# A change to a kernel

A Trainium2 kernel in Tile. Each change is traced through the code before it is run; then its result is given, and at the end why.

## The inputs

From the reference program:

~~~python
kernel_name = 'mk_sandwich_d4_jaxref_r8_0198a7'
~~~

The reference program's inputs, by name, type and shape:

~~~text
L0_attn_x: float32 [8, 256, 128]
L0_attn_w_q: float32 [128, 1024]
L0_attn_w_k: float32 [128, 1024]
L0_attn_w_v: float32 [128, 2048]
L0_attn_w_a: float32 [128, 16]
L0_attn_w_b: float32 [128, 16]
L0_attn_w_g: float32 [128, 2048]
L0_attn_w_out: float32 [2048, 128]
L0_attn_A_log: float32 [16]
L0_attn_dt_bias: float32 [16]
L0_attn_conv_q: float32 [1024, 4]
L0_attn_conv_k: float32 [1024, 4]
L0_attn_conv_v: float32 [2048, 4]
L0_attn_norm_w: float32 [128]
L0_ffn_wqkv: float32 [2, 128, 1536]
L0_ffn_q_scale: float32 [2, 64]
L0_ffn_k_scale: float32 [2, 64]
L0_ffn_wo: float32 [2, 512, 128]
L0_ffn_ln_g: float32 [2, 128]
L0_ffn_ln_b: float32 [2, 128]
L0_ffn_w1: float32 [2, 128, 682]
L0_ffn_b1: float32 [2, 682]
L0_ffn_w2: float32 [2, 341, 128]
L0_ffn_b2: float32 [2, 128]
L1_attn_W1_q: float32 [64, 256]
L1_attn_W2_q: float32 [64, 256]
L1_attn_W1_k: float32 [64, 128]
L1_attn_W2_k: float32 [64, 128]
L1_attn_Wv: float32 [128, 128]
L1_attn_bv: float32 [128]
L1_attn_Wo: float32 [128, 128]
L1_attn_bo: float32 [128]
L1_ffn_w1_w: float32 [512, 128]
L1_ffn_w1_s: float32 [512]
L1_ffn_w2_w: float32 [512, 128]
L1_ffn_w2_s: float32 [512]
L1_ffn_h1_w: float32 [512, 512]
L1_ffn_h1_s: float32 [512]
L1_ffn_h2_w: float32 [512, 512]
L1_ffn_h2_s: float32 [512]
L1_ffn_w3_w: float32 [128, 512]
L1_ffn_w3_s: float32 [128]
L2_attn_Wq: float32 [128, 1024]
L2_attn_Wk: float32 [128, 1024]
L2_attn_Wv: float32 [128, 1024]
L2_attn_Wo: float32 [1024, 128]
L2_ffn_gate_W: float32 [128, 8]
L2_ffn_gate_b: float32 [8]
L2_ffn_expert_W: float32 [8, 128, 128]
L2_ffn_expert_b: float32 [8, 128]
L3_attn_ln1_w: float32 [128]
L3_attn_ln1_b: float32 [128]
L3_attn_ln2_w: float32 [128]
L3_attn_ln2_b: float32 [128]
L3_attn_m1_W_in: float32 [512, 128]
L3_attn_m1_conv_w: float32 [256, 4]
L3_attn_m1_conv_b: float32 [256]
L3_attn_m1_W_xp: float32 [136, 256]
L3_attn_m1_W_dt: float32 [256, 8]
L3_attn_m1_dt_b: float32 [256]
L3_attn_m1_A_log: float32 [256, 64]
L3_attn_m1_D: float32 [256]
L3_attn_m1_W_out: float32 [128, 256]
L3_attn_m2_W_in: float32 [512, 128]
L3_attn_m2_conv_w: float32 [256, 4]
L3_attn_m2_conv_b: float32 [256]
L3_attn_m2_W_xp: float32 [136, 256]
L3_attn_m2_W_dt: float32 [256, 8]
L3_attn_m2_dt_b: float32 [256]
L3_attn_m2_A_log: float32 [256, 64]
L3_attn_m2_D: float32 [256]
L3_attn_m2_W_out: float32 [128, 256]
L3_ffn_w_gate: int32 [384, 128]
L3_ffn_w_up: int32 [384, 128]
L3_ffn_w_down: int32 [128, 384]
~~~

## The kernel

This version passes the check below. Parts that the changes do not touch are left out, as marked.

~~~python
from contextlib import ExitStack
import numpy as np
import concourse.bass as bass
import concourse.tile as tile
from concourse import mybir
F32 = mybir.dt.float32
BF16 = mybir.dt.bfloat16
I32 = mybir.dt.int32
AF = mybir.ActivationFunctionType
ALU = mybir.AluOpType
AX = mybir.AxisListType
PSUM = bass.MemoryType.PSUM
P = 128
NB = 8
L = 256
NT = NB * L // P
D = 128
EPS = 1e-5
NEG = -1e30
LEVELS = (1, 2, 4, 8, 16, 32)
# ... lines 21 to 33 left out
def shape_constants():
    i = np.arange(P)
    row, col = i[:, None], i[None, :]
    c = {
        "ident": (row == col),
        "flip": (row + col == P - 1),
        "ones": np.ones((P, P)),
        "upto": (row <= col),
# ... lines 42 to 47 left out
    c["levels"] = np.stack(
# ... lines 49 to 52 left out
    c["band"] = np.stack([np.where((key <= q) & (key >= q - 64), 0.0, NEG) for q, key in ((row, col), (P + row, own))], 1)
    half = np.arange(0, 64, 2, dtype=np.float32)
    inv = (1.0 / np.float32(10000.0) ** (half / np.float32(64))).astype(np.float32)
    t = np.arange(L, dtype=np.float32)
    fr = (t[:, None] * inv[None, :]).astype(np.float32)
    fr = np.concatenate([fr, fr], 1)
    base = (half + np.float32(0.4 * 64)) / np.float32(1.4 * 64)
    power = (t - L // 2) / np.float32(32)
    sc = (base[None, :] ** power[:, None]).astype(np.float32)
    sc = np.concatenate([sc, sc], 1)
    cos, sin = np.cos(fr), np.sin(fr)
# ... lines 64 to 71 stand in the diff
    o = {"x": a["L0_attn_x"].reshape(NT, P, D)}
    perm = (np.arange(8).reshape(2, 4).T.reshape(1, 8) + 8 * np.arange(2)[:, None]).reshape(-1)
    perm = (perm[:, None] * 64 + np.arange(64)[None, :]).reshape(-1)
    q, k, v = a["L0_attn_w_q"][:, perm], a["L0_attn_w_k"][:, perm], a["L0_attn_w_v"]
    cq, ck, cv = a["L0_attn_conv_q"][perm].T, a["L0_attn_conv_k"][perm].T, a["L0_attn_conv_v"].T
    o["l0a_w"] = np.stack([np.concatenate([q[:, h * 512:][:, :512], k[:, h * 512:][:, :512], v[:, h * 1024:][:, :1024]], 1) for h in range(2)])
    o["l0a_conv"] = np.stack([np.concatenate([cq[:, h * 512:][:, :512], ck[:, h * 512:][:, :512], cv[:, h * 1024:][:, :1024]], 1) for h in range(2)])
    o["l0a_wab"] = np.concatenate([a["L0_attn_w_a"], a["L0_attn_w_b"]], 1)
    o["l0a_wg"] = a["L0_attn_w_g"]
    o["l0a_wout"] = a["L0_attn_w_out"].reshape(16, P, D)
    o["l0a_alog"] = a["L0_attn_A_log"]
    o["l0a_dtb"] = a["L0_attn_dt_bias"]
    o["l0a_norm"] = a["L0_attn_norm_w"].reshape(P, 1)
    o["l0f_wqkv"] = a["L0_ffn_wqkv"]
    o["l0f_qs"] = np.stack([a["L0_ffn_q_scale"], a["L0_ffn_k_scale"]], 1)
    o["l0f_wo"] = a["L0_ffn_wo"].reshape(2, 4, P, D).transpose(0, 2, 1, 3)
    o["l0f_lng"], o["l0f_lnb"] = a["L0_ffn_ln_g"].T, a["L0_ffn_ln_b"].T
    pad = [(0, 0)] * 2
    w1 = a["L0_ffn_w1"].reshape(2, D, 2, 341)
    o["l0f_w1"] = np.pad(w1, pad + [(0, 0), (0, 43)]).reshape(2, D, 768)
    b1 = np.pad(a["L0_ffn_b1"].reshape(2, 2, 341), pad + [(0, 43)])
    o["l0f_b1"] = b1.reshape(2, 6, P).transpose(2, 0, 1)
    o["l0f_w2"] = np.pad(a["L0_ffn_w2"], [(0, 0), (0, 43), (0, 0)]).reshape(2, 3, P, D).transpose(0, 2, 1, 3)
    o["l0f_b2"] = a["L0_ffn_b2"].reshape(1, 2, D)
    k1, k2 = (a[f"L1_attn_W{n}_k"].reshape(16, 4, D)[:, ::-1].reshape(64, D) for n in "12")
    q1, q2 = a["L1_attn_W1_q"], a["L1_attn_W2_q"]
# ... lines 98 to 104 stand in the diff
    o["l1f_s"] = np.stack([a[f"L1_ffn_{n}_s"].reshape(4, P) for n in ("w1", "w2", "h1", "h2")]).transpose(2, 0, 1)
    o["l1f_s3"] = a["L1_ffn_w3_s"]
    o["l2a_w"] = np.stack([a[f"L2_attn_W{n}"] for n in "qkv"], 1)
    o["l2a_wo"] = a["L2_attn_Wo"].reshape(8, P, D).transpose(1, 0, 2)
    o["l2f_gw"] = a["L2_ffn_gate_W"]
    o["l2f_gb"] = a["L2_ffn_gate_b"]
    o["l2f_w"] = a["L2_ffn_expert_W"].transpose(1, 0, 2)
    o["l2f_b"] = a["L2_ffn_expert_b"].reshape(1, 8 * D)
    o["l3a_ln"] = np.stack([a[f"L3_attn_ln{n}"] for n in ("1_w", "1_b", "2_w", "2_b")])
    for m in ("m1", "m2"):
        p = f"L3_attn_{m}_"
        o[f"l3a_{m}_win"] = a[p + "W_in"].T
        dt, B, C = np.split(a[p + "W_xp"], (8, 72))
        o[f"l3a_{m}_wxp"] = np.concatenate([B, C, dt]).T.reshape(2, P, 136).transpose(1, 0, 2)
        o[f"l3a_{m}_wdt"] = np.concatenate([a[p + "W_dt"].T, a[p + "dt_b"][None, :]], 0)
        o[f"l3a_{m}_conv"] = a[p + "conv_w"].T
        o[f"l3a_{m}_wout"] = a[p + "W_out"].T.reshape(2, P, D).transpose(1, 0, 2)
        o[f"l3a_{m}_alog"] = a[p + "A_log"].reshape(2, P, 64).transpose(1, 0, 2)
        cols = [a[p + n][:, None] for n in ("conv_b", "dt_b", "D")]
        o[f"l3a_{m}_cols"] = np.concatenate(cols, 1).reshape(2, P, 3).transpose(1, 0, 2)
    o["l3f_w"] = np.stack([a["L3_ffn_w_gate"].T, a["L3_ffn_w_up"].T], 1)
    o["l3f_wd"] = a["L3_ffn_w_down"].T.reshape(3, P, D).transpose(1, 0, 2)
    return {k: np.ascontiguousarray(v) for k, v in o.items()}
class Ctx:
    def __init__(self, tc, I, es):
        self.tc, self.nc, self.I = tc, tc.nc, I
        self.const = es.enter_context(tc.tile_pool(name="const", bufs=1))
        self.small = es.enter_context(tc.tile_pool(name="small", bufs=4))
        self.turn = 0
    def load(self, name, shape, pool=None, ap=None, dtype=F32, bcast=False, eng=None):
        pool = pool or self.const
        t = pool.tile(shape, dtype, name="w_" + name)
        ap = self.I[name] if ap is None else ap
        if bcast:
            ap = ap.partition_broadcast(P)
        (eng or self.nc.sync).dma_start(out=t, in_=ap)
        return t
    def evac(self, out, in_, eng=None):
        if eng is None:
            self.turn ^= 1
            eng = "sv"[self.turn]
        if eng == "s":
            self.nc.scalar.copy(out, in_)
        else:
            self.nc.vector.tensor_copy(out, in_)
    def rsqrt(self, out, in_, bias, scale=1.0):
        self.nc.scalar.activation(out, in_, AF.Sqrt, bias=bias, scale=scale)
        self.nc.vector.reciprocal(out, out)
# ... lines 153 to 163 left out
    def norm_steps(self, dst, src, n):
        nc = self.nc
        st = self.small.tile([P, n, 6], F32, name="ln_st")
        mv = self.small.tile([P, n, 2], F32, name="ln_mv")
        rs = self.small.tile([P, n], F32, name="ln_rs")
        for i in range(n):
            nc.vector.bn_stats(out=st[:, i, :], in_=src[:, i, :])
            nc.vector.bn_aggr(out=mv[:, i, :], in_=st[:, i, :])
        yield
        nc.gpsimd.tensor_scalar(rs, mv[:, :, 1], EPS, None, ALU.add)
        nc.gpsimd.tensor_tensor(rs, rs, self.mhalf.to_broadcast([P, n]), ALU.pow)
        for i in range(4):
            yield
        nc.vector.scalar_tensor_tensor(mv[:, :, 0], mv[:, :, 0], -1.0, rs, ALU.mult, ALU.mult)
        for i in range(n):
            nc.scalar.activation(dst[:, i, :], src[:, i, :], AF.Identity, bias=mv[:, i, 0:1], scale=rs[:, i:i + 1])
        yield
    def add_normed(self, pool, y, i0, n):
        t = pool.tile([P, n, D], F32, name="yn")
        self.layernorm(t, y, n)
        xs = self.x[:, i0:i0 + n, :]
        self.nc.gpsimd.tensor_tensor(xs, xs, t, ALU.add)
    def normed_T(self, pool, psum, dst, off, keep=None, tag="a", xtag=None):
        nc = self.nc
        if off:
            nc.gpsimd.memset(dst[:, :, 0:off], 0.0)
        for g in range(NT // 4):
            xn = keep[:, 4 * g:4 * g + 4, :] if keep is not None else pool.tile([P, 4, D], F32, name="xn", tag=xtag or "xn")
            self.layernorm(xn, self.x[:, 4 * g:4 * g + 4, :], 4)
            self.transposed(psum, dst[:, 2 * g:2 * g + 2, off:off + L], xn, tag)
    def transposed(self, psum, dst, src, tag="a"):
        ps = psum.tile([P, 512], F32, name="ps_t", tag=tag)
# ... lines 196 to 203 left out
        nc.scalar.activation(u, u, AF.Exp, scale=-1.0)
# ... lines 205 to 208 left out
def over(ap, n, axis):
    a = ap.unsqueeze(axis)
    s = list(a.shape)
    s[axis] = n
    return a.to_broadcast(s)
def l0_attn(k):
    nc, I, x = k.nc, k.I, k.x
    R2, H4, C2 = range(2), range(4), range(2)
    HALF = (slice(0, 64), slice(64, 128))
    with ExitStack() as es:
        w = es.enter_context(k.tc.tile_pool(name="l0a_w", bufs=1))
        raw = es.enter_context(k.tc.tile_pool(name="l0a_raw", bufs=1))
        s1 = es.enter_context(k.tc.tile_pool(name="l0a_s1", bufs=1))
        s2 = es.enter_context(k.tc.tile_pool(name="l0a_s2", bufs=2))
        s3 = es.enter_context(k.tc.tile_pool(name="l0a_s3", bufs=3))
        psum = es.enter_context(k.tc.tile_pool(name="l0a_ps", bufs=2, space=PSUM))
        psum2 = es.enter_context(k.tc.tile_pool(name="l0a_ps2", bufs=3, space=PSUM))
        def pa():
            return psum.tile([P, 512], F32, name="ps_a", tag="a")
        def pb():
            return psum2.tile([P, 2, 512], F32, name="ps_b", tag="b")
        after = k.load("c_after", [P, P], w)
        causal, ident16 = w.tile([P, P], BF16, name="causal"), w.tile([P, P], BF16, name="ident16")
# ... lines 232 to 242 left out
        def weights(h):
            for j in range(4):
                sl = slice(j * 512, (j + 1) * 512)
                wr = raw.tile([P, 512], F32, name="wr")
                nc.sync.dma_start(out=wr, in_=I["l0a_w"][h, :, sl])
                for tap in range(4):
                    cv = raw.tile([P, 512], F32, name="cv", bufs=2)
                    nc.scalar.dma_start(out=cv, in_=I["l0a_conv"][h, tap, sl].partition_broadcast(P))
                    nc.vector.tensor_tensor(wk[h][:, tap, sl], wr, cv, ALU.mult)
            nc.sync.dma_start(out=wg[h], in_=I["l0a_wg"][:, h * 1024:(h + 1) * 1024])
            nc.sync.dma_start(out=wo[h], in_=I["l0a_wout"][8 * h:8 * h + 8].rearrange("h p d -> p h d"))
            nc.vector.tensor_scalar(wo[h], wo[h], norm_w, None, ALU.mult)
        xT = s1.tile([P, NB, 3 + L], F32, name="xT")
        k.normed_T(s2, psum, xT, 3, xtag="gU")
# ... lines 257 to 260 left out
        ps = pa()
# ... lines 262 to 264 left out
        ps3 = ps.rearrange("p (i c) -> p i c", c=32)
# ... lines 266 to 273 left out
        ps = pa()
# ... lines 275 to 291 left out
        def prepare(h2, b, c, o):
# ... lines 293 to 296 left out
            for j in range(4):
# ... lines 298 to 303 left out
                dst = qkf if j < 2 else vf
                nc.scalar.activation(dst[:, (j % 2) * 512:(j % 2 + 1) * 512], ps, AF.Silu)
            var = s1.tile([P, 5, 8, 64], F32, name="var")
            sq = var[:, 0:2].rearrange("p a h d -> p (a h d)")
# ... lines 308 to 330 left out
            T = s2.tile([P, 4, 3, P], F32, name="T")
# ... lines 332 to 380 left out
        def inverses(os, Yf):
            XY, Z = {}, {}
            for n in range(len(LEVELS)):
# ... lines 384 to 400 left out
                for c in C2:
                    X, Y = XY[c][:, 0], XY[c][:, 1]
# ... lines 403 to 509 left out
def in_turns(tasks, width):
    done, live, todo = set(), [], list(tasks)
    while live or todo:
        while len(live) < width:
            at = next((i for i, (_, after, _) in enumerate(todo) if done.issuperset(after)), None)
            if at is None:
                break
            name, _, steps = todo.pop(at)
            live.append((name, steps))
        for task in list(live):
            if next(task[1], task) is task:
                live.remove(task)
                done.add(task[0])
def l0_ffn(k):
    nc = k.nc
    HALF = (slice(0, 64), slice(64, 128))
    H4, R2 = range(4), range(2)
    with ExitStack() as es:
        s1 = es.enter_context(k.tc.tile_pool(name="l0f_s1", bufs=1))
        s2 = es.enter_context(k.tc.tile_pool(name="l0f_s2", bufs=2))
        s3 = es.enter_context(k.tc.tile_pool(name="l0f_s3", bufs=3))
        psum = es.enter_context(k.tc.tile_pool(name="l0f_ps", bufs=4, space=PSUM))
        def pb():
            return psum.tile([P, 2, 512], F32, name="ps_b", tag="b")
# ... lines 534 to 536 left out
        band, ident16 = s1.tile([P, 2, P], BF16, name="band16"), s1.tile([P, P], BF16, name="ident16")
        nc.vector.tensor_copy(band, k.band)
        nc.vector.tensor_copy(ident16, k.ident)
        Vs = [s1.tile([P, 3, 8, 65], F32, name=f"V{j}") for j in range(3)]
# ... lines 541 to 549 left out
        Ts = {}
# ... lines 551 to 553 left out
        def turned(g):
# ... lines 555 to 558 left out
            ps3 = ps[:, 0, :].rearrange("p (b t) -> p b t", t=L)
            nc.scalar.copy(hT[0:64, 2 * g:2 * g + 2, 0:L], ps3[0:64])
            nc.scalar.copy(hT[64:128, 2 * g:2 * g + 2, 1:L + 1], ps3[64:128])
        def values(l, b):
            w, V = k.l0f[l], Vs[(NB * l + b) % 3]
            ps = pb()
            for c in R2:
                nc.tensor.matmul(ps[:, c, :], hT[:, b, c * P:(c + 1) * P], w["wqkv"][:, 1024:1536], start=True, stop=True)
            yield
            nc.scalar.copy(V[:, 0:2, :, 0:64].rearrange("p c h d -> p (c h) d"), ps.rearrange("p c (h d) -> p (c h) d", d=64))
            yield
            for c in R2:
                nc.gpsimd.tensor_copy(V[HALF[1 - c], 2, :, 0:64], V[HALF[1 - c], c, :, 0:64])
        def queries(l, b, c):
# ... lines 573 to 577 left out
            heads = "p a (h d) -> p (a h) d"
            sq = s2.tile([P, 16, 64], F32, name="sq", tag="t2")
            nc.scalar.activation(sq.rearrange("p h d -> p (h d)"), ps.rearrange("p a c -> p (a c)"), AF.Square)
            yield
            rn = s3.tile([P, 16], F32, name="rn")
# ... lines 583 to 602 left out
            if c == 0:
                Ts[b] = s3.tile([P, 2, 4, 2, P], F32, name="T")
            yield
            nc.scalar.copy(Ts[b][:, :, :, c, :].rearrange("p a h t -> p (a h) t"), ps.rearrange("p a (h t) -> p (a h) t", t=P))
        def attend(l, b, c):
            w, T, V = k.l0f[l], Ts[b], Vs[(NB * l + b) % 3]
# ... lines 609 to 611 left out
            for p in H4:
                for hf in R2:
                    for r in R2:
                        rows = HALF[r]
# ... lines 616 to 634 left out
            pT = s2.tile([P, 2, 4, P], F32, name="pT")
# ... lines 636 to 657 left out
            oT = s2.tile([P, 4, P], F32, name="oT")
# ... lines 659 to 665 left out
        def feed_forward(l, g):
            w, i0 = k.l0f[l], 4 * g
# ... lines 668 to 695 left out
            for t in H4:
                o = slice(t * D, (t + 1) * D)
                nc.tensor.matmul(ps[:, 0, o], k.ones[0:1, :], k.l0f_b2[:, l, :], start=True, stop=False)
# ... lines 699 to 701 left out
            ys = y[:, i0:i0 + 4, :]
            nc.vector.tensor_tensor(ys, ps[:, 0, :].rearrange("p (i d) -> p i d", d=D), ys, ALU.add)
            if l:
                yn = s2.tile([P, 4, D], F32, name="yn", tag="h")
                yield from k.norm_steps(yn, ys, 4)
                xs = k.x[:, i0:i0 + 4, :]
                nc.gpsimd.tensor_tensor(xs, xs, yn, ALU.add)
        tasks = []
        for l in range(2):
            for g in range(4):
                if l == 0:
                    tasks.append(((0, "n", g), (), first(g)))
                tasks.append(((l, "t", g), ((l - 1, "f", g) if l else (l, "n", g),), turned(g)))
                for b in (2 * g, 2 * g + 1):
                    n = NB * l + b - 3
                    room = [(n // NB, "a", n % NB, c) for c in R2 if n >= 0]
                    tasks.append(((l, "v", b), [(l, "t", g)] + room, values(l, b)))
                    for c in R2:
                        tasks.append(((l, "q", b, c), [(l, "t", g)] + room + [(l, "q", b, 0)] * c, queries(l, b, c)))
                    for c in R2:
                        tasks.append(((l, "a", b, c), [(l, "v", b)] + [(l, "q", b, j) for j in range(c + 1)], attend(l, b, c)))
                tasks.append(((l, "f", g), [(l, "a", b, c) for b in (2 * g, 2 * g + 1) for c in R2], feed_forward(l, g)))
# ... lines 724 to 824 stand in the diff
    k.l1f_s3 = k.load("l1f_s3", [P, D], pool, bcast=True)
def l1_ffn(k):
    nc = k.nc
    with ExitStack() as es:
        s1 = es.enter_context(k.tc.tile_pool(name="l1f_s1", bufs=1))
        s2 = es.enter_context(k.tc.tile_pool(name="l1f_s2", bufs=2))
        psum = es.enter_context(k.tc.tile_pool(name="l1f_ps", bufs=8, space=PSUM))
        def pa():
            return psum.tile([P, 512], F32, name="ps_a", tag="a")
        xT = s1.tile([P, NB, L], F32, name="xT")
        k.normed_T(s2, psum, xT, 0)
        s = k.l1f_s
        for blk in range(4):
            rhs = xT[:, 2 * blk:2 * blk + 2, :]
            h = s2.tile([P, 4, 512], F32, name="h0")
            for oc in range(4):
                p1, p2 = pa(), pa()
                o = slice(oc * P, (oc + 1) * P)
                nc.tensor.matmul(p1, k.l1f_w12[:, 0, o], rhs, start=True, stop=True)
                nc.tensor.matmul(p2, k.l1f_w12[:, 1, o], rhs, start=True, stop=True)
                sl = s2.tile([P, 512], F32, name="sl")
                nc.scalar.activation(sl, p1, AF.Silu, scale=s[:, 0, oc:oc + 1])
                nc.vector.scalar_tensor_tensor(h[:, oc, :], p2, s[:, 1, oc:oc + 1], sl, ALU.mult, ALU.mult)
            for n in range(2):
                hn = s2.tile([P, 4, 512], F32, name=f"h{n + 1}")
                for oc in range(4):
                    ps = pa()
                    for kc in range(4):
                        nc.tensor.matmul(ps, k.l1f_h[:, n, kc, oc * P:(oc + 1) * P], h[:, kc, :], start=kc == 0, stop=kc == 3)
                    nc.scalar.activation(hn[:, oc, :], ps, AF.Gelu, scale=s[:, 2 + n, oc:oc + 1])
                h = hn
            ps = pa()
            for t in range(4):
                for kc in range(4):
                    nc.tensor.matmul(ps[:, t * D:(t + 1) * D], h[:, kc, t * P:(t + 1) * P], k.l1f_w3[:, kc, :], start=kc == 0, stop=kc == 3)
            y = s2.tile([P, 4, D], F32, name="y")
            nc.vector.tensor_tensor(y, ps.rearrange("p (i d) -> p i d", d=D), over(k.l1f_s3, 4, 1), ALU.mult)
            k.add_normed(s2, y, 4 * blk, 4)
def load_l2_attn(k, pool):
# ... lines 864 to 945 stand in the diff
    k.rank = k.load("c_rank", [P, NT, 8], pool)
def l2_ffn(k):
    nc = k.nc
    with ExitStack() as es:
        s1 = es.enter_context(k.tc.tile_pool(name="l2f_s1", bufs=1))
        s2 = es.enter_context(k.tc.tile_pool(name="l2f_s2", bufs=2))
        psum = es.enter_context(k.tc.tile_pool(name="l2f_ps", bufs=4, space=PSUM))
        psum2 = es.enter_context(k.tc.tile_pool(name="l2f_ps2", bufs=2, space=PSUM))
        xT = s1.tile([P, NB, L], F32, name="xT")
        k.normed_T(s2, psum, xT, 0)
        def lhsT(i):
            return xT[:, i // 2, (i % 2) * P:(i % 2 + 1) * P]
        def routing(name):
            return s1.tile([P, NT, 8], F32, name=name)
        ps = psum.tile([P, 512], F32, name="ps_g", tag="a")
# ... lines 961 to 965 left out
        v.tensor_tensor(p, ps[:, 0:128].rearrange("p (i e) -> p i e", e=8), over(k.l2f_gb, NT, 1), ALU.add)
        v.tensor_scalar(p, p, 1e-4, None, ALU.max)
        v.tensor_reduce(best, p, AX.X, ALU.max)
        v.tensor_tensor(p, p, over(best, 8, 2), ALU.subtract)
        nc.scalar.activation(p, p, AF.Exp)
        v.tensor_reduce(best, p, AX.X, ALU.add)
        v.reciprocal(best, best)
# ... lines 973 to 1012 left out
def l3_attn(k):
    nc = k.nc
    U = 2 * L
    N = 64
    HALF = (slice(0, 64), slice(64, 128))
    with ExitStack() as es:
        s1 = es.enter_context(k.tc.tile_pool(name="l3a_s1", bufs=1))
        s2 = es.enter_context(k.tc.tile_pool(name="l3a_s2", bufs=2))
        s3 = es.enter_context(k.tc.tile_pool(name="l3a_s3", bufs=3))
        dram = es.enter_context(k.tc.tile_pool(name="l3a_d", bufs=2, space=bass.MemoryType.DRAM))
        psum = es.enter_context(k.tc.tile_pool(name="l3a_ps", bufs=3, space=PSUM))
        psumy = es.enter_context(k.tc.tile_pool(name="l3a_psy", bufs=1, space=PSUM))
        def pb(name="ps_a"):
            return psum.tile([P, 2, U], F32, name=name, tag="b")
# ... lines 1027 to 1055 left out
        def prologue(u, o):
            g, m = divmod(u, 2)
            w = k.l3a[m]
            if m == 0:
                xs = xns[g] = s2.tile([P, 4, D], F32, name="xn")
# ... lines 1061 to 1065 left out
            xT, CL = xTs[u % 2], CLs[u % 2]
# ... lines 1067 to 1141 left out
        def epilogue(u, o):
# ... lines 1143 to 1163 left out
            xs = s2.tile([P, 4, D], F32, name=f"x1{m}")
# ... lines 1165 to 1174 left out
            xs = x1s[g]
# ... lines 1176 to 1224 left out
                o["py"] = psumy.tile([P, 4, 2, P], F32, name="ps_y")
# ... lines 1226 to 1273 left out
def l3_ffn(k):
    nc = k.nc
    with ExitStack() as es:
        s1 = es.enter_context(k.tc.tile_pool(name="l3f_s1", bufs=1))
        s2 = es.enter_context(k.tc.tile_pool(name="l3f_s2", bufs=2))
        psum = es.enter_context(k.tc.tile_pool(name="l3f_ps", bufs=8, space=PSUM))
        def pa():
            return psum.tile([P, 512], F32, name="ps_a", tag="a")
        for f, i in zip((k.l3f_w, k.l3f_wd), k.l3f_i):
            nc.vector.tensor_scalar(f, i, 1.0 / 127.0, None, ALU.mult)
        xT = s1.tile([P, NB, L], F32, name="xT")
        k.normed_T(s2, psum, xT, 0)
        for blk in range(4):
# ... lines 1287 to 1301 left out
            k.evac(y.rearrange("p i d -> p (i d)"), ps)
            k.add_normed(s2, y, 4 * blk, 4)
# ... lines 1304 to 1313 left out
def program(tc, I, out, layers):
    nc = tc.nc
    with ExitStack() as es:
        k = Ctx(tc, I, es)
        k.x = k.const.tile([P, NT, D], F32, name="x")
        nc.sync.dma_start(out=k.x, in_=I["x"].rearrange("i p d -> p i d"))
        for n in ("ident", "ones", "upto"):
            setattr(k, n, k.load("c_" + n, [P, P]))
        k.eps = k.const.tile([P, 1], F32, name="eps")
        nc.vector.memset(k.eps, EPS)
        k.mhalf = k.const.tile([P, 1], F32, name="mhalf")
        nc.vector.memset(k.mhalf, -0.5)
        k.eps6 = k.const.tile([P, 1], F32, name="eps6")
        nc.vector.memset(k.eps6, 1e-6)
# ... lines 1328 to 1335 stand in the diff
                new.append((cm, cm.__enter__()))
# ... lines 1337 to 1349 stand in the diff
    from concourse.bass_utils import run_bass_kernel_spmd
    arrays = {n: np.asarray(a) for n, a in inputs.items()}
    feeds = laid_out(arrays) | {"c_" + n: a for n, a in shape_constants().items()}
    nc = bacc.Bacc("TRN2", target_bir_lowering=False, num_devices=1)
    aps = {
        n: nc.dram_tensor(f"in_{n}", a.shape, mybir.dt.from_np(a.dtype), kind="ExternalInput").ap()
        for n, a in feeds.items()
    }
# ... lines 1358 to 1361 left out
    return r.results[0]["out_0"].reshape(NB, L, D)
~~~

## The check

Each version is built for the chip and then run in the instruction-level simulator with its race detector on. The run must end, and the outputs must be finite and agree with the reference within bounds. A version can fail by a data race, a semaphore race, a deadlock, NaN or inf, wrong values, a read of memory that it has not written, or a refusal by the build. The simulator fills memory that was never written with NaN and refuses most reads of bytes that still belong to an earlier tile. Tile gives a tile its slot at its first write; tiles of one tag take their slots in the order in which the code first writes them, while other ready work may be reordered; a deadlock over slots is found when the kernel is built.

## Change 1, to the kernel above

~~~diff
--- before.py
+++ after.py
@@ -64,8 +64,8 @@
     sin = np.concatenate([-sin[:, :32], sin[:, 32:]], 1)
     rot = np.stack([np.stack([8.0 * cos * sc, 8.0 * sin * sc]), np.stack([cos / sc, sin / sc])])
     c["rot"] = rot.reshape(2, 2, 2, P, 64).transpose(3, 2, 1, 0, 4)
-    sg = np.zeros((16, 6)) + np.array([-1.0, 1.0, -1.0, -1.0, 1.0, -1.0]) * 6.0 ** -0.5
-    c["plucker"] = np.broadcast_to(sg, (P, 16, 6))
+    sg = np.zeros((2, 16, 6)) + np.array([-1.0, 1.0, -1.0, -1.0, 1.0, -1.0]) * 6.0 ** -0.5
+    c["plucker"] = np.broadcast_to(sg, (P, 2, 16, 6))
     c["rank"] = np.broadcast_to(8.0 - np.arange(8), (P, NT, 8))
     return {k: np.ascontiguousarray(v, dtype=np.float32) for k, v in c.items()}
 def laid_out(a):
@@ -98,7 +98,7 @@
     o["l1a_w"] = np.concatenate([q1[:, :D], q2[:, :D], k1, k2, a["L1_attn_Wv"]], 0).T
     o["l1a_wp"] = np.concatenate([q1[:, D:], q2[:, D:]], 0).T
     o["l1a_wo"] = a["L1_attn_Wo"].T
-    o["l1a_b"] = np.stack([a["L1_attn_bv"], a["L1_attn_bo"]]).reshape(1, 2, D)
+    o["l1a_b"] = np.stack([a["L1_attn_bv"], a["L1_attn_bo"]])
     o["l1f_w12"] = np.stack([a["L1_ffn_w1_w"].T, a["L1_ffn_w2_w"].T], 1)
     o["l1f_h"] = np.stack([a[f"L1_ffn_h{n}_w"].T.reshape(4, P, 512) for n in "12"]).transpose(2, 0, 1, 3)
     o["l1f_w3"] = a["L1_ffn_w3_w"].T.reshape(4, P, D).transpose(1, 0, 2)
@@ -724,101 +724,161 @@
         in_turns([(n, list(a), s) for n, a, s in tasks], 4)
 def load_l1_attn(k, pool):
     k.l1a_w, k.l1a_wp = k.load("l1a_w", [P, 384], pool), k.load("l1a_wp", [P, P], pool)
-    k.l1a_wo, k.l1a_b = k.load("l1a_wo", [P, P], pool), k.load("l1a_b", [1, 2, D], pool)
-    k.plucker = k.load("c_plucker", [P, 16, 6], pool)
+    k.l1a_wo, k.l1a_b = k.load("l1a_wo", [P, P], pool), k.load("l1a_b", [P, 2, D], pool, bcast=True)
+    k.plucker = k.load("c_plucker", [P, 2, 16, 6], pool)
+    k.l1a_mask = k.load("c_causalT", [P, P], pool)
 def l1_attn(k):
     nc = k.nc
+    H4, R2, C2 = range(4), range(2), range(2)
     with ExitStack() as es:
         s1 = es.enter_context(k.tc.tile_pool(name="l1a_s1", bufs=1))
         s2 = es.enter_context(k.tc.tile_pool(name="l1a_s2", bufs=2))
+        s3 = es.enter_context(k.tc.tile_pool(name="l1a_s3", bufs=3))
         psum = es.enter_context(k.tc.tile_pool(name="l1a_ps", bufs=4, space=PSUM))
-        psum4 = es.enter_context(k.tc.tile_pool(name="l1a_ps4", bufs=1, space=PSUM))
-        def pa():
-            return psum.tile([P, 512], F32, name="ps_a", tag="a")
+        def pb():
+            return psum.tile([P, 2, 512], F32, name="ps_b", tag="b")
+        mask, ident16 = s1.tile([P, 2, P], BF16, name="mask16"), s1.tile([P, P], BF16, name="ident16")
+        nc.gpsimd.memset(mask, 0.0)
+        nc.vector.tensor_copy(mask[:, 0, :], k.l1a_mask)
+        nc.vector.tensor_copy(ident16, k.ident)
         xT = s1.tile([P, NB, 1 + L], F32, name="xT")
-        k.normed_T(s2, psum, xT, 1)
+        nc.gpsimd.memset(xT[:, :, 0:1], 0.0)
         lps, vas = [], []
         for j in range(2):
-            lp = s1.tile([P, 32, 32], F32, name=f"lp{j}")
+            lp = s1.tile([P, 2, 2, 16, 32], F32, name=f"lp{j}")
             nc.gpsimd.memset(lp, 0.0)
-            va = s1.tile([P, 2, 16, 9], F32, name=f"va{j}")
-            nc.gpsimd.memset(va, 1.0)
             lps.append(lp)
+        for j in range(3):
+            va = s1.tile([P, 2, 16, 32], F32, name=f"va{j}")
+            nc.gpsimd.memset(va, 0.0)
+            nc.gpsimd.memset(va[:, :, :, 8:9], 1.0)
             vas.append(va)
-        for b in range(NB):
-            T = s2.tile([P, 2, 4, 2, P], F32, name="T")
-            va = vas[b % 2]
-            for c in range(2):
-                ps = pa()
-                nc.tensor.matmul(ps[:, 0:384], xT[:, b, 1 + c * P:1 + (c + 1) * P], k.l1a_w, start=True, stop=False)
-                nc.tensor.matmul(ps[:, 0:128], xT[:, b, c * P:(c + 1) * P], k.l1a_wp, start=False, stop=False)
-                nc.tensor.matmul(ps[:, 256:384], k.ones[0:1, :], k.l1a_b[:, 0, :], start=False, stop=True)
-                pp = s2.tile([P, 2, 2, 64], F32, name="pp")
-                k.evac(pp, ps[:, 0:256].rearrange("p (a b c) -> p b a c", a=2, b=2))
-                k.evac(va[:, c, :, 0:8], ps[:, 256:384].rearrange("p (h d) -> p h d", d=8))
-                pq = pp.rearrange("p b a (h i) -> p b (a h) i", i=4)
-                prod = s2.tile([P, 32, 4, 4], F32, name="prod")
-                nc.vector.tensor_tensor(prod, over(pq[:, 0], 4, 3), over(pq[:, 1], 4, 2), ALU.mult)
-                ln = s2.tile([P, 32, 6], F32, name="ln")
-                for o, i in ((0, 0), (3, 1), (5, 2)):
-                    nc.vector.tensor_tensor(ln[:, :, o:o + 3 - i], prod[:, :, i, i + 1:4], prod[:, :, i + 1:4, i], ALU.subtract)
-                sq = s2.tile([P, 32, 6], F32, name="sq")
-                nc.gpsimd.tensor_tensor(sq, ln, ln, ALU.mult)
-                rn = s2.tile([P, 32], F32, name="rn")
-                nc.vector.tensor_reduce(rn, sq, AX.X, ALU.add)
-                nc.vector.tensor_scalar(rn, rn, 1e-24, None, ALU.max)
-                k.rsqrt(rn, rn, 0.0)
-                lp = lps[c]
-                nc.vector.tensor_tensor(lp[:, 0:16, 0:6], ln[:, 0:16], over(rn[:, 0:16], 6, 2), ALU.mult)
-                kl, kp, kr = ln[:, 16:32], lp[:, 16:32, 0:6], rn[:, 16:32]
-                nc.gpsimd.tensor_tensor(kl, kl, k.plucker, ALU.mult)
-                ends = "p h (a b) -> p h a b"
-                nc.vector.tensor_tensor(
-                    kp.rearrange(ends, b=2)[:, :, 0:3:2, :], kl.rearrange(ends, b=2)[:, :, 0:3:2, :], over(over(kr, 2, 2), 2, 3), ALU.mult,
-                )
-                for o, i in ((2, 3), (3, 2)):
-                    nc.vector.tensor_tensor(kp[:, :, o], kl[:, :, i], kr, ALU.mult)
-                for n in range(2):
-                    ps = pa()
-                    for g in range(4):
-                        nc.tensor.transpose(ps[:, g * P:(g + 1) * P], lp[:, 16 * n + 4 * g:16 * n + 4 * g + 4, :], k.ident)
-                    k.evac(T[:, n, :, c, :], ps.rearrange("p (g t) -> p g t", t=P))
+        Ts = {}
+        def normed(g):
+            xn = s2.tile([P, 4, D], F32, name="xn")
+            yield from k.norm_steps(xn, k.x[:, 4 * g:4 * g + 4, :], 4)
+            ps = pb()
+            for j in H4:
+                nc.tensor.transpose(ps[:, 0, j * P:(j + 1) * P], xn[:, j, :], k.ident)
+            yield
+            nc.scalar.copy(xT[:, 2 * g:2 * g + 2, 1:1 + L], ps[:, 0, :].rearrange("p (b t) -> p b t", t=L))
+        def lines(b):
+            ps, va = pb(), vas[b % 3]
+            for c in C2:
+                o = c * P
+                nc.tensor.matmul(ps[:, c, 0:384], xT[:, b, 1 + o:1 + o + P], k.l1a_w, start=True, stop=False)
+                nc.tensor.matmul(ps[:, c, 0:128], xT[:, b, o:o + P], k.l1a_wp, start=False, stop=True)
+            yield
+            bv = over(k.l1a_b[:, 0, :].rearrange("p (h d) -> p h d", d=8), 2, 1)
+            nc.vector.tensor_tensor(va[:, :, :, 0:8], ps[:, :, 256:384].rearrange("p c (h d) -> p c h d", d=8), bv, ALU.add)
+            pp = s2.tile([P, 2, 2, 2, 64], F32, name="pp")
+            for a in R2:
+                nc.scalar.copy(pp[:, :, a].rearrange("p b c h -> p c b h"), ps[:, :, a * P:(a + 1) * P].rearrange("p c (b h) -> p c b h", b=2))
+            yield
+            pq = pp.rearrange("p b a c (h i) -> p b (a c h) i", i=4)
+            prod = s2.tile([P, 64, 4, 4], F32, name="prod")
+            nc.vector.tensor_tensor(prod, over(pq[:, 0], 4, 3), over(pq[:, 1], 4, 2), ALU.mult)
+            ln = s2.tile([P, 64, 6], F32, name="ln")
+            for o, i in ((0, 0), (3, 1), (5, 2)):
+                nc.vector.tensor_tensor(ln[:, :, o:o + 3 - i], prod[:, :, i, i + 1:4], prod[:, :, i + 1:4, i], ALU.subtract)
+            yield
+            sq = s2.tile([P, 64, 6], F32, name="sq")
+            nc.gpsimd.tensor_tensor(sq, ln, ln, ALU.mult)
+            kl = ln[:, 32:64]
+            nc.gpsimd.tensor_tensor(kl, kl, k.plucker.rearrange("p c h i -> p (c h) i"), ALU.mult)
+            yield
+            rn = s2.tile([P, 64], F32, name="rn")
+            nc.vector.tensor_reduce(rn, sq, AX.X, ALU.add)
+            nc.vector.tensor_scalar(rn, rn, 1e-24, None, ALU.max)
+            yield
+            nc.scalar.activation(rn, rn, AF.Sqrt)
+            yield
+            nc.vector.reciprocal(rn, rn)
+            lp = lps[b % 2].rearrange("p a c h i -> p (a c h) i")
+            nc.vector.tensor_tensor(lp[:, 0:32, 0:6], ln[:, 0:32], over(rn[:, 0:32], 6, 2), ALU.mult)
+            kp, kr = lp[:, 32:64, 0:6], rn[:, 32:64]
+            ends = "p h (a b) -> p h a b"
+            nc.vector.tensor_tensor(
+                kp.rearrange(ends, b=2)[:, :, 0:3:2, :], kl.rearrange(ends, b=2)[:, :, 0:3:2, :], over(over(kr, 2, 2), 2, 3), ALU.mult,
+            )
+            for o, i in ((2, 3), (3, 2)):
+                nc.vector.tensor_tensor(kp[:, :, o], kl[:, :, i], kr, ALU.mult)
+            yield
+            T = Ts[b] = s2.tile([P, 2, 4, 2, P], F32, name="T")
+            for n in R2:
+                ps = pb()
+                for c in C2:
+                    for g in H4:
+                        nc.tensor.transpose(ps[:, c, g * P:(g + 1) * P], lps[b % 2][:, n, c, 4 * g:4 * g + 4, :], k.ident)
+                yield
+                k.evac(T[:, n].rearrange("p g c t -> p c g t"), ps.rearrange("p c (g t) -> p c g t", t=P), "vs"[n])
+        def attend(b):
+            T, va = Ts[b], vas[b % 3]
             p0 = s2.tile([P, 4, 4, L], F32, name="p0")
             p1 = s2.tile([P, 4, 4, P], F32, name="p1")
-            for kc, g0, ng in ((0, 0, 2), (0, 2, 2), (1, 0, 4)):
-                nq = L if kc == 0 else P
-                ps = psum4.tile([P, 4, 512], F32, name="ps_s")
-                for g in range(ng):
-                    for r in range(4):
-                        rows = slice(32 * r, 32 * r + 6)
-                        nc.tensor.matmul(ps[:, r, g * nq:(g + 1) * nq], T[rows, 1, g0 + g, kc, :], T[rows, 0, g0 + g, kc:2, :], start=True, stop=True)
-                dst = p1 if kc else p0[:, :, g0:g0 + 2, :]
-                nc.scalar.activation(dst, ps.rearrange("p r (g t) -> p r g t", t=nq), AF.Exp)
-            for pm in (p0[:, :, :, 0:P], p1):
-                for r in range(4):
-                    nc.gpsimd.tensor_tensor(pm[:, r], pm[:, r], over(k.upto, 4, 1), ALU.mult)
+            for r0 in (0, 2):
+                for kc, g0, ng in ((0, 0, 2), (0, 2, 2), (1, 0, 4)):
+                    nq = P if kc else L
+                    ps = pb()
+                    for r in R2:
+                        m = over(mask[:, 0, :], 4, 1) if kc else over(mask.rearrange("p c t -> p (c t)"), 2, 1)
+                        nc.tensor.matmul(ps[:, r, :], ident16, m, start=True, stop=True)
+                    for g in range(ng):
+                        for r in R2:
+                            rows = slice(32 * (r0 + r), 32 * (r0 + r) + 6)
+                            nc.tensor.matmul(
+                                ps[:, r, g * nq:(g + 1) * nq], T[rows, 1, g0 + g, kc, :], T[rows, 0, g0 + g, kc:2, :],
+                                start=False, stop=True, skip_group_check=True,
+                            )
+                    yield
+                    dst = (p1 if kc else p0)[:, r0:r0 + 2, g0:g0 + ng, :]
+                    nc.scalar.activation(dst, ps.rearrange("p r (g t) -> p r g t", t=nq), AF.Exp)
+                    yield
+            ps = pb()
+            o4 = ps.rearrange("p a (g t) -> p (a g) t", t=L)
+            for g in H4:
+                for r in H4:
+                    nc.tensor.matmul(o4[32 * r:32 * r + 32, g, :], va[:, 0, 4 * g + r, :], p0[:, r, g, :], start=True, stop=False, skip_group_check=True)
+                for r in H4:
+                    nc.tensor.matmul(o4[32 * r:32 * r + 32, g, P:L], va[:, 1, 4 * g + r, :], p1[:, r, g, :], start=False, stop=True, skip_group_check=True)
+            yield
+            oh = s2.tile([P, 4, L], F32, name="oh")
+            k.evac(oh, o4)
+            yield
+            ps = pb()
+            for c in C2:
+                for g in H4:
+                    nc.tensor.transpose(ps[:, c, g * P:(g + 1) * P], oh[:, g, c * P:(c + 1) * P], k.ident)
+            yield
+            ph = ps.rearrange("p c (h d) -> p c h d", d=32)
+            ri = s3.tile([P, 2, 16], F32, name="ri")
+            nc.vector.reciprocal(ri, ph[:, :, :, 8])
+            o = s2.tile([P, 2, 16, 8], F32, name="o")
+            nc.vector.tensor_tensor(o, ph[:, :, :, 0:8], over(ri, 8, 3), ALU.mult)
+            yield
+            ps = pb()
+            for c in C2:
+                nc.tensor.transpose(ps[:, 0, c * P:(c + 1) * P], o[:, c].rearrange("p h d -> p (h d)"), k.ident)
+            yield
+            oT = s2.tile([P, 2, P], F32, name="oT")
+            k.evac(oT.rearrange("p c t -> p (c t)"), ps[:, 0, 0:L])
+            yield
+            for c in C2:
+                nc.tensor.matmul(ps[:, 1, c * P:(c + 1) * P], oT[:, c, :], k.l1a_wo, start=True, stop=True)
+            yield
             y = s2.tile([P, 2, D], F32, name="y")
-            for c in range(2):
-                ps = pa()
-                for h in range(16):
-                    o = slice(9 * h, 9 * h + 9)
-                    nc.tensor.matmul(ps[:, o], p0[:, h % 4, h // 4, c * P:(c + 1) * P], va[:, 0, h, :], start=True, stop=c == 0)
-                    if c:
-                        nc.tensor.matmul(ps[:, o], p1[:, h % 4, h // 4, :], va[:, 1, h, :], start=False, stop=True)
-                ph = ps[:, 0:144].rearrange("p (h d) -> p h d", d=9)
-                ri = s2.tile([P, 16], F32, name="ri")
-                nc.vector.reciprocal(ri, ph[:, :, 8])
-                o = s2.tile([P, 16, 8], F32, name="o")
-                nc.vector.tensor_tensor(o, ph[:, :, 0:8], over(ri, 8, 2), ALU.mult)
-                ps = pa()
-                nc.tensor.transpose(ps[:, 0:P], o.rearrange("p h d -> p (h d)"), k.ident)
-                oT = s2.tile([P, P], F32, name="oT")
-                k.evac(oT, ps[:, 0:P])
-                ps = pa()
-                nc.tensor.matmul(ps[:, 0:D], k.ones[0:1, :], k.l1a_b[:, 1, :], start=True, stop=False)
-                nc.tensor.matmul(ps[:, 0:D], oT, k.l1a_wo, start=False, stop=True)
-                k.evac(y[:, c, :], ps[:, 0:D])
-            k.add_normed(s2, y, 2 * b, 2)
+            nc.vector.tensor_tensor(y, ps[:, 1, 0:L].rearrange("p (c d) -> p c d", d=D), over(k.l1a_b[:, 1, :], 2, 1), ALU.add)
+            yield from k.norm_steps(y, y, 2)
+            xs = k.x[:, 2 * b:2 * b + 2, :]
+            nc.gpsimd.tensor_tensor(xs, xs, y, ALU.add)
+        tasks = []
+        for g in range(4):
+            tasks.append((("n", g), (), normed(g)))
+            for b in (2 * g, 2 * g + 1):
+                room = [("l", b - 1)] * (b > 0) + [("a", b - 2)] * (b > 1)
+                tasks.append((("l", b), [("n", g)] + room, lines(b)))
+                tasks.append((("a", b), [("l", b)], attend(b)))
+        in_turns(tasks, 4)
 def load_l1_ffn(k, pool):
     k.l1f_w12, k.l1f_h = k.load("l1f_w12", [P, 2, 512], pool), k.load("l1f_h", [P, 2, 4, 512], pool)
     k.l1f_w3, k.l1f_s = k.load("l1f_w3", [P, 4, D], pool), k.load("l1f_s", [P, 4, 4], pool)
@@ -864,82 +924,133 @@
     k.l2a_w, k.l2a_wo = k.load("l2a_w", [P, 3, 1024], pool), k.load("l2a_wo", [P, 8, D], pool)
 def l2_attn(k):
     nc = k.nc
+    H4, R2, C2 = range(4), range(2), range(2)
     with ExitStack() as es:
         s1 = es.enter_context(k.tc.tile_pool(name="l2a_s1", bufs=1))
         s2 = es.enter_context(k.tc.tile_pool(name="l2a_s2", bufs=2))
+        s3 = es.enter_context(k.tc.tile_pool(name="l2a_s3", bufs=3))
         psum = es.enter_context(k.tc.tile_pool(name="l2a_ps", bufs=4, space=PSUM))
-        psum2 = es.enter_context(k.tc.tile_pool(name="l2a_ps2", bufs=2, space=PSUM))
-        def pa():
-            return psum.tile([P, 512], F32, name="ps_a", tag="a")
+        def pb():
+            return psum.tile([P, 2, 512], F32, name="ps_b", tag="b")
         xT = s1.tile([P, NB, L], F32, name="xT")
-        k.normed_T(s2, psum, xT, 0)
-        for b in range(NB):
-            T = s2.tile([P, 8, 2, L], F32, name="T", bufs=1)
-            for hp in range(8):
-                ps = pa()
-                for n in range(2):
-                    nc.tensor.matmul(ps[:, n * L:(n + 1) * L], k.l2a_w[:, n, hp * P:(hp + 1) * P], xT[:, b, :], start=True, stop=True)
-                k.evac(T[:, hp].rearrange("p n t -> p (n t)"), ps)
-            V = s2.tile([P, 2, 1024], F32, name="V")
-            for c in range(2):
-                for j in range(2):
-                    ps = pa()
-                    nc.tensor.matmul(ps, xT[:, b, c * P:(c + 1) * P], k.l2a_w[:, 2, j * 512:(j + 1) * 512], start=True, stop=True)
-                    k.evac(V[:, c, j * 512:(j + 1) * 512], ps)
-            oT = s2.tile([P, 8, L], F32, name="oT")
-            for u in range(4):
-                heads = [4 * u + 2 * hl + r for r in range(2) for hl in range(2)]
-                s = s2.tile([P, 2, 4, L], F32, name="s")
-                m = s2.tile([P, 8, 4], F32, name="m")
-                for c in range(2):
-                    ps = psum2.tile([P, 1024], F32, name="ps_b", tag="b")
-                    for i, h in enumerate(heads):
-                        rows = slice(64 * (h % 2), 64 * (h % 2) + 64)
-                        nc.tensor.matmul(ps[:, i * L:(i + 1) * L], T[rows, h // 2, 0, c * P:(c + 1) * P], T[rows, h // 2, 1, :], start=True, stop=True)
-                    mc = m[:, 4 * c:4 * c + 4, :]
-                    ps3 = ps.rearrange("p (n t) -> p n t", t=64)
-                    nc.vector.tensor_reduce(mc.rearrange("p h j -> p (h j)"), ps3, AX.X, ALU.max)
-                    for j in range(1, 4):
-                        nc.vector.tensor_tensor(mc[:, :, j], mc[:, :, j - 1], mc[:, :, j], ALU.max)
-                    nc.vector.tensor_tensor(s[:, c].rearrange("p h (j t) -> p (h j) t", t=64), ps3, over(mc.rearrange("p h j -> p (h j)"), 64, 2), ALU.subtract)
-                    nc.scalar.activation(s[:, c], s[:, c], AF.Exp, scale=0.125)
-                sj = s.rearrange("p c h (j t) -> p (c h j) t", t=64)
-                l = s2.tile([P, 8, 4], F32, name="l")
-                nc.vector.tensor_reduce(l.rearrange("p h j -> p (h j)"), sj, AX.X, ALU.add)
-                a = s2.tile([P, 8, 3], F32, name="a")
-                nc.vector.tensor_tensor(a, m[:, :, 0:3], m[:, :, 1:4], ALU.subtract)
-                nc.scalar.activation(a, a, AF.Exp, scale=0.125)
-                t = s2.tile([P, 8], F32, name="t")
+        Ts, Vs, oTs = {}, {}, {}
+        def normed(g):
+            xn = s2.tile([P, 4, D], F32, name="xn")
+            yield from k.norm_steps(xn, k.x[:, 4 * g:4 * g + 4, :], 4)
+            ps = pb()
+            for j in H4:
+                nc.tensor.transpose(ps[:, 0, j * P:(j + 1) * P], xn[:, j, :], k.ident)
+            yield
+            nc.scalar.copy(xT[:, 2 * g:2 * g + 2, :], ps[:, 0, :].rearrange("p (b t) -> p b t", t=L))
+        def values(b):
+            Vs[b] = s2.tile([P, 2, 1024], F32, name="V")
+            for c in C2:
+                ps = pb()
+                for j in R2:
+                    nc.tensor.matmul(ps[:, j, :], xT[:, b, c * P:(c + 1) * P], k.l2a_w[:, 2, j * 512:(j + 1) * 512], start=True, stop=True)
+                yield
+                k.evac(Vs[b][:, c, :], ps.rearrange("p j d -> p (j d)"), "s")
+                yield
+        def keys(b, f):
+            T = Ts[b, f] = s3.tile([P, 2, 4, L], F32, name="T")
+            for n in R2:
+                ps = pb()
+                for p in H4:
+                    hp = 4 * f + p
+                    nc.tensor.matmul(ps[:, p // 2, p % 2 * L:(p % 2 + 1) * L], k.l2a_w[:, n, hp * P:(hp + 1) * P], xT[:, b, :], start=True, stop=True)
+                yield
+                nc.scalar.activation(T[:, n].rearrange("p h t -> p (h t)"), ps.rearrange("p j d -> p (j d)"), AF.Copy, scale=1.0 if n else 0.125)
+                yield
+        def attend(b, u):
+            T, V = Ts[b, u // 2], Vs[b]
+            if u == 0:
+                oTs[b] = s2.tile([P, 8, L], F32, name="oT")
+            e = s3.tile([P, 2, 4, L], F32, name="e")
+            nm = s3.tile([P, 2, 4, 4], F32, name="nm")
+            for c in C2:
+                ps = pb()
+                for hl in R2:
+                    for r in R2:
+                        rows, p = slice(64 * r, 64 * r + 64), 2 * (u % 2) + hl
+                        nc.tensor.matmul(ps[:, r, hl * L:(hl + 1) * L], T[rows, 0, p, c * P:(c + 1) * P], T[rows, 1, p, :], start=True, stop=True)
+                yield
+                mc = nm[:, c]
+                nc.vector.tensor_reduce(mc.rearrange("p h j -> p (h j)"), ps.rearrange("p r (n t) -> p (r n) t", t=64), AX.X, ALU.max, negate=True)
                 for j in range(1, 4):
-                    nc.vector.tensor_tensor(t, a[:, :, j - 1], l[:, :, j - 1], ALU.mult)
-                    nc.vector.tensor_tensor(l[:, :, j], t, l[:, :, j], ALU.add)
-                wt = s2.tile([P, 8, 4], F32, name="wt")
-                nc.vector.reciprocal(wt, l)
-                nc.vector.tensor_tensor(a, a, wt[:, :, 0:3], ALU.mult)
-                for j in (2, 1, 0):
-                    nc.vector.tensor_tensor(wt[:, :, j], wt[:, :, j + 1], a[:, :, j], ALU.mult)
-                nc.gpsimd.tensor_tensor(sj, sj, over(wt.rearrange("p h j -> p (h j)"), 64, 2), ALU.mult)
-                pT = s2.tile([P, 4, 2, 2, P], F32, name="pT")
-                for i in range(4):
-                    ps = pa()
-                    for kb in range(2):
-                        for c in range(2):
+                    nc.vector.tensor_tensor(mc[:, :, j], mc[:, :, j - 1], mc[:, :, j], ALU.min)
+                yield
+                for i in H4:
+                    nc.scalar.activation(e[:, c, i, :], ps[:, i // 2, i % 2 * L:(i % 2 + 1) * L], AF.Exp, bias=mc[:, i, 3:4])
+                yield
+            nmf, ej = nm.rearrange("p c h j -> p (c h) j"), e.rearrange("p c h (j t) -> p (c h j) t", t=64)
+            a = s3.tile([P, 8, 3], F32, name="a")
+            nc.vector.tensor_tensor(a, nmf[:, :, 0:3], over(nmf[:, :, 3], 3, 2), ALU.subtract)
+            nc.vector.tensor_scalar(a, a, 80.0, None, ALU.min)
+            l = s3.tile([P, 8, 4], F32, name="l")
+            nc.vector.tensor_reduce(l.rearrange("p h j -> p (h j)"), ej, AX.X, ALU.add)
+            nc.scalar.activation(a, a, AF.Exp)
+            for j in range(1, 4):
+                nc.vector.tensor_tensor(l[:, :, j], l[:, :, j - 1], l[:, :, j], ALU.add)
+            nc.vector.tensor_tensor(l[:, :, 0:3], l[:, :, 0:3], a, ALU.mult)
+            nc.vector.reciprocal(l, l)
+            yield
+            nc.gpsimd.tensor_scalar(l, l, 1.0, None, ALU.min)
+            for j in (2, 1, 0):
+                nc.gpsimd.tensor_tensor(l[:, :, j], l[:, :, j + 1], l[:, :, j], ALU.mult)
+            for c in C2:
+                ec, lc = ej[:, 16 * c:16 * c + 16], l[:, 4 * c:4 * c + 4].rearrange("p h j -> p (h j)")
+                nc.gpsimd.tensor_tensor(ec, ec, over(lc, 64, 2), ALU.mult)
+            yield
+            yield
+            pT = s3.tile([P, 4, 2, 2, P], F32, name="pT")
+            for i0 in (0, 2):
+                ps = pb()
+                for c in C2:
+                    for i in R2:
+                        for kb in R2:
                             o = (2 * kb + c) * P
-                            nc.tensor.transpose(ps[:, o:o + P], s[:, c, i, kb * P:(kb + 1) * P], k.ident)
-                    k.evac(pT[:, i].rearrange("p k c t -> p (k c t)"), ps)
-                ps = pa()
-                for i, h in enumerate(heads):
-                    rows, o = slice(64 * (h % 2), 64 * (h % 2) + 64), (i % 2) * L
-                    for kb in range(2):
-                        nc.tensor.matmul(ps[rows, o:o + L], V[:, kb, h * 64:(h + 1) * 64], pT[:, i, kb, :, :], start=kb == 0, stop=kb == 1)
-                k.evac(oT[:, 2 * u:2 * u + 2, :].rearrange("p h t -> p (h t)"), ps)
-            ps = pa()
-            for c in range(2):
+                            nc.tensor.transpose(ps[:, i, o:o + P], e[:, c, i0 + i, kb * P:(kb + 1) * P], k.ident)
+                yield
+                k.evac(pT[:, i0:i0 + 2].rearrange("p i k c t -> p (i k c t)"), ps.rearrange("p i c -> p (i c)"), "vs"[i0 // 2])
+                yield
+            ps = pb()
+            for kb in R2:
+                for hl in R2:
+                    for r in R2:
+                        h = 4 * u + 2 * hl + r
+                        nc.tensor.matmul(
+                            ps[64 * r:64 * r + 64, hl, 0:L], V[:, kb, h * 64:(h + 1) * 64], pT[:, 2 * r + hl, kb, :, :],
+                            start=kb == 0, stop=kb == 1, skip_group_check=True,
+                        )
+            yield
+            k.evac(oTs[b][:, 2 * u:2 * u + 2, :], ps[:, :, 0:L], "s")
+        def result(b):
+            ps = pb()
+            for c in C2:
                 for hp in range(8):
-                    nc.tensor.matmul(ps[:, c * D:(c + 1) * D], oT[:, hp, c * P:(c + 1) * P], k.l2a_wo[:, hp, :], start=hp == 0, stop=hp == 7)
+                    nc.tensor.matmul(ps[:, 0, c * D:(c + 1) * D], oTs[b][:, hp, c * P:(c + 1) * P], k.l2a_wo[:, hp, :], start=hp == 0, stop=hp == 7)
+            yield
             y = s2.tile([P, 2, D], F32, name="y")
-            k.evac(y.rearrange("p i d -> p (i d)"), ps[:, 0:256])
-            k.add_normed(s2, y, 2 * b, 2)
+            k.evac(y.rearrange("p i d -> p (i d)"), ps[:, 0, 0:256], "s")
+            yield from k.norm_steps(y, y, 2)
+            xs = k.x[:, 2 * b:2 * b + 2, :]
+            nc.gpsimd.tensor_tensor(xs, xs, y, ALU.add)
+        tasks = []
+        for g in range(4):
+            tasks.append((("n", g), (), normed(g)))
+            for b in (2 * g, 2 * g + 1):
+                room = [("a", b - 2, u) for u in H4 if b > 1]
+                tasks.append((("v", b), [("n", g)] + room, values(b)))
+                for f in R2:
+                    n = 2 * b + f - 3
+                    room = [("a", n // 2, 2 * (n % 2) + u) for u in R2 if n >= 0]
+                    tasks.append((("k", b, f), [("n", g)] + room, keys(b, f)))
+                    for u in (2 * f, 2 * f + 1):
+                        n = 4 * b + u - 3
+                        room = [("r", b - 2)] * (u == 0 and b > 1) + [("a", n // 4, n % 4)] * (n >= 0)
+                        tasks.append((("a", b, u), [("v", b), ("k", b, f)] + room, attend(b, u)))
+                tasks.append((("r", b), [("a", b, u) for u in H4], result(b)))
+        in_turns(tasks, 4)
 def load_l2_ffn(k, pool):
     k.l2f_gw, k.l2f_gb = k.load("l2f_gw", [P, 8], pool), k.load("l2f_gb", [P, 8], pool, bcast=True)
     k.l2f_w, k.l2f_b = k.load("l2f_w", [P, 8, D], pool), k.load("l2f_b", [1, 8 * D], pool)
@@ -1328,8 +1439,8 @@
         layers = list(layers)
         while layers and layers[0][0] is None:
             layers.pop(0)[1](k)
-        pools = []
         def weights(first, last, side):
+            last = min(last, len(layers))
             new = []
             for n in range(last - 1, first - 1, -1):
                 cm = tc.tile_pool(name=f"w{n}", bufs=1, side=side, reuse_waits="tile")
@@ -1337,13 +1448,14 @@
             for n in range(first, last):
                 layers[n][0](k, new[last - 1 - n][1])
             return new
-        early = min(3, len(layers))
-        pools = weights(0, early, None)
+        pools = weights(0, 3, None)
         for n, (_, layer) in enumerate(layers):
             layer(k)
             pools.pop()[0].__exit__(None, None, None)
             if n == 0:
-                pools = weights(early, len(layers), "right") + pools
+                pools = weights(3, 5, "right") + pools
+            if n == 2:
+                pools = weights(5, 7, None) + pools
         nc.sync.dma_start(out=out.rearrange("i p d -> p i d"), in_=k.x)
 def kernel(**inputs):
     import concourse.bacc as bacc
~~~

### Trace

1. Hunks in order.
 - Constants: `plucker` gains a chunk axis, [P, 2, 16, 6].
 - `l1a_b` becomes a [2, D] array.
 - `load_l1_attn`: bias broadcast over partitions, plus `k.l1a_mask` from `c_causalT`.
 - `l1_attn`: rewritten as tasks `normed`, `lines` and `attend`, one PSUM tag "b" of 4 two-bank slots, mask added by matmul, `va` padded to 32 columns, three `va` tiles.
 - `l2_attn`: rewritten as `normed`, `values`, `keys`, `attend` and `result`, softmax against one overall maximum.
 - `program`: weight pools opened in groups 0-2, 3-4 and 5-6.

2. Constants and loads. `partition_broadcast(P)` of [2, 128] gives [P, 2, 128], which matches the tile. `k.plucker.rearrange("p c h i -> p (c h) i")` gives [P, 32, 6], matching `kl = ln[:, 32:64]`. The name `causalT` would be defined in the left-out lines 42 to 47. Its presence and its 0/NEG content cannot be read, so this remains a residual doubt.

3. Pool stack. Assume seven layers with loaders. `weights(0, 3, None)` returns [w2, w1, w0], and w0 pops first. After n=0 the list is [w4, w3, w2, w1]. n=1 pops w1 and n=2 pops w2, leaving [w4, w3]. Then [w6, w5] go in front, and w3, w4, w5, w6 pop in layer order. Each side stays last-in first-out. `last = min(last, len(layers))` leaves empty ranges for short lists. Each layer's loader still runs before that layer.

4. SBUF in `l1_attn`, bytes per partition.
 - s1: 512 + 256 + 8224 + 2·8192 + 3·4096 = 37664.
 - s2: 2·(2048+2048+4096+1536+1536+256+8192+16384+8192+4096+1024+1024+1024) = 102912. s3: 384.
 - Weights: w1 4864, w2 23104, w3 16384, w4 8768, in all 53120.
 - Const and small: about 10.6 KB.
 The total is near 204.7 KB against about 208 KiB (about 212,800 bytes), which fits with about 8 KB over. `l2_attn` takes 8192 + 38912 + 74784 = 121888, plus 25152, const, and w5/w6, whose sizes are only partly printed. Over 50 KB is left for those.

5. PSUM slots: 4·2 banks = 8. Does any task hold two `pb()` tiles? `lines` finishes copying its first before the transposes, and the n loop evacuates each one. `attend` reads each before the next, and the last `ps` serves both `oT` and the output. With `in_turns(tasks, 4)` at most four are held, so there is no slot cycle.

6. Start of the queue. `normed` has no prerequisites, so n0 to n3 are all live while `xn` has two slots. xn0 and xn1 are written. The write of xn2 waits for the transposes of xn0, which need only xn0 and a PSUM slot, and four exist. Nothing in that chain waits on xn2. The `small` tags have four slots for four tasks.

7. Layer 1 room. `lines(b)` needs l(b-1) and a(b-2), so `T`, with two slots, holds b and b-1 only. At most two `attend` tasks are live, matching p0 and p1. For b=0 the room list is empty; for b=7 it is l6 and a5. `va[b % 3]` was last read by a(b-3), finished before l(b-1) began.

8. Layer 1 projection. Columns 0:128 hold q1,q2 and 128:256 hold k1,k2. The copy places a, c and b so that `(a c h)` gives 64 rows: q 0..31, k 32..63. That matches `lps` viewed as `(a c h)`. `sq` reads `ln` before `kl` is changed, both on GpSimd and tracked by Tile. The dropped bias matmul is replaced by adding `bv`, shape [P, 2, 16, 8]. The second matmul with start=False covers columns 0:128, whose bits the first set, so it adds. Column 0 of `xT` is zeroed.

9. Scores. The mask matmul writes all 512 columns of bank r with start=True. For kc=0 the pattern is causal then zero, twice, matching g·256. For kc=1 it is causal four times, matching g·128. Then K=6 matmuls add with start=False where bits are set. Could two row tiles meet in one bank? Bank r receives only row tile r0+r plus the full-row mask matmul, which occupies that row group too. The next r0 takes a new tile. Exp of about -1e30 gives 0 and live scores are products of unit vectors, so no overflow.

10. Values product. Head 4g+r goes to partitions 32r:32r+32, bank g//2. At g=1, start=True clears bits of bank 0 after g=0 has already added its p1 part. That holds only if PE order is kept. Tile leaves same-bank TensorE pairs in queue order, and matmuls complete in program order. Is every partition of `oh` written? Padding columns 9:32 of `va` are memset, so yes. After transposing, index g·128+32r+d equals 32·(4g+r)+d, so `ph` column 8 is the sum. Causal keys include self, so the sum is positive.

11. Output. `y` takes the second bank of `ps`, each half with its own complete group. `norm_steps(y, y, 2)` reads statistics first and then writes elementwise in place.

12. Layer 2 indices. p = 2·(u%2)+hl equals hp-4f. Row tile r writes bank r. Head slot i = 2r+hl is used in `e`, `pT` and the last matmul alike. In that matmul each bank×quadrant gets one start at kb=0, then its kb=1 add.

13. Layer 2 algebra. Before, block j had weight exp(s-m_j)·∏a_k/(l_3∏l_k), and ∏a_k = exp(m_j-m_3). Now `e` is exp(s-m_3), and the cumulative `l` times exp(m_3-m_k) restores l_k. The reciprocals multiplied from the right give the same product. The scale 0.125 has moved into q. The clamp at 80 and `min` with 1 act only on extreme gaps. A sum underflowing to zero would give an inf before the min, but that needs a gap near 90 or more, which the printed lines do not settle.

14. Layer 2 room. After the norms: v0, k00, k01, v1. Then a00, a01, a02, k10, three T tiles and three e tiles. Next a03, a10, a11, k11; then r0, a12, a13, v2. Attends chain by three, `V` needs all a(b-2), and `oT` needs r(b-2). `oTs[b]` is made at the start of a(b,0), ahead of a(b,1) in the list. The late trips keep the same room entries.

15. Operands. GpSimd touches only SBUF tiles. Each Vector instruction has at most one PSUM input. The Trainium skill forbids two engines in one bank at once; `va` on Vector and `pp` on Scalar read the same banks, and Tile serialises those pairs.

16. Weighing. No certain fault was found. The riskiest new access is the accumulate into `o4` beside a later start=True in the same bank, closed by the loop order over g on the in-order PE. Unseen `causalT` and the space margin remain as doubts. The forecast is a pass.

Verdict before the run: it passes the check (chance of passing: 82 in 100).

### Result

The version passed the check. It also gave the right result on a Trainium2 chip.

## Why change 1 passed

A near version was refused by the build:

~~~text
ValueError: Not enough space for pool "l1a_s2" with 100.5 kb per partition, max_allocated=0 in MemoryType.SB. There was 86.28125 kb per partition left
  Pool allocated at kernel.py:735
  line 1470, in kernel: program(tc, aps, out, LAYERS)
  line 1426, in program: with ExitStack() as es:
~~~

From that version to this one:

~~~diff
--- before.py
+++ after.py
@@ -966,5 +966,5 @@
             if u == 0:
                 oTs[b] = s2.tile([P, 8, L], F32, name="oT")
-            e = s2.tile([P, 2, 4, L], F32, name="e")
+            e = s3.tile([P, 2, 4, L], F32, name="e")
             nm = s3.tile([P, 2, 4, 4], F32, name="nm")
             for c in C2:
@@ -1003,5 +1003,5 @@
             yield
             yield
-            pT = s2.tile([P, 4, 2, 2, P], F32, name="pT")
+            pT = s3.tile([P, 4, 2, 2, P], F32, name="pT")
             for i0 in (0, 2):
                 ps = pb()
@@ -1047,5 +1047,6 @@
                     tasks.append((("k", b, f), [("n", g)] + room, keys(b, f)))
                     for u in (2 * f, 2 * f + 1):
-                        room = [("r", b - 2)] * (u == 0 and b > 1)
+                        n = 4 * b + u - 3
+                        room = [("r", b - 2)] * (u == 0 and b > 1) + [("a", n // 4, n % 4)] * (n >= 0)
                         tasks.append((("a", b, u), [("v", b), ("k", b, f)] + room, attend(b, u)))
                 tasks.append((("r", b), [("a", b, u) for u in H4], result(b)))
@@ -1439,6 +1440,6 @@
         while layers and layers[0][0] is None:
             layers.pop(0)[1](k)
-        pools = []
         def weights(first, last, side):
+            last = min(last, len(layers))
             new = []
             for n in range(last - 1, first - 1, -1):
@@ -1448,11 +1449,12 @@
                 layers[n][0](k, new[last - 1 - n][1])
             return new
-        early = min(3, len(layers))
-        pools = weights(0, early, None)
+        pools = weights(0, 3, None)
         for n, (_, layer) in enumerate(layers):
             layer(k)
             pools.pop()[0].__exit__(None, None, None)
             if n == 0:
-                pools = weights(early, len(layers), "right") + pools
+                pools = weights(3, 5, "right") + pools
+            if n == 2:
+                pools = weights(5, 7, None) + pools
         nc.sync.dma_start(out=out.rearrange("i p d -> p i d"), in_=k.x)
 def kernel(**inputs):
~~~

The place where the near version ran out of room is SBUF during `l1_attn`. Its pool `l1a_s2` takes 102912 bytes, which is the 100.5 kb of the message.

The near version was refused there with 86.28125 kb left, short by 14.21875 kb. It ran `pools = weights(early, len(layers), "right") + pools` after layer 0, so the later layers' weights, `w5` and `w6` included, were resident during layer 1.

This version opens only `weights(3, 5, "right")` at that point. It delays the rest to `if n == 2:` with `weights(5, 7, None)`, when `w1` and `w2` have been popped. During layer 1 the weight pools are then `w1` to `w4`: 4864 + 23104 + 16384 + 8768 = 53120 bytes. With s1 at 37664, s2 at 102912, s3 at 384 and about 10.6 thousand for const and small, the sum is near 204.7 thousand of the about 208 KiB (about 212,800 bytes) usable.

The rule that a pool must fit in what is left comes from the message; the 208 KiB comes from the SBUF skill page. The sizes of `w5` and `w6` are only partly printed, so their share is inferred.

The added third slots for `e` and `pT` belong to `l2_attn` and do not bear on this refusal. Order inside layer 1 rests on `room = [("l", b - 1)] * (b > 0) + [("a", b - 2)] * (b > 1)`, which keeps `T`, `p0` and `p1` within two slots.

The trace in hindsight. The forecast was right. Step 4 decided it: its 102912 bytes equal the message's 100.5 kb, and its 53120 rightly leaves out `w5` and `w6`. It did not say that the old opening order would have overflowed, and step 16 ranked the `o4` accumulate as riskiest, with space only as a doubt.

Step 2 rested on the left-out lines that define `causalT`, step 3 on an assumed seven layers, and step 4 on const and `w5`/`w6` sizes not fully printed. The pass settles that the mask input exists and serves, that the space suffices, and that the underflow asked about in step 13 did no harm on these inputs. Other inputs were not run.

To carry over. When a rewrite enlarges a layer's working pools while later layers' weights are prefetched, list which weight pools are open during that layer and add them to its own pools in bytes.
